# A change to a kernel

A Trainium2 kernel in raw Bass. Each change is traced through the code before it is run; then its result is given, and at the end why.

## The inputs

From the reference program:

~~~python
kernel_name = 'mk_lm_tower_d1_tok_ids512_r4_483175'
~~~

The reference program's inputs, by name, type and shape:

~~~text
x: int32 [2, 1024]
L0_tok_emb_table: float32 [125, 128]
L0_tok_conv_w: float32 [128, 4, 2]
L0_attn_Wq: float32 [512, 128]
L0_attn_Wk: float32 [512, 128]
L0_attn_Wv: float32 [512, 128]
L0_attn_Wo: float32 [128, 512]
L0_ffn_ln_g: float32 [128]
L0_ffn_ln_b: float32 [128]
L0_ffn_attn_w: float32 [128, 128]
L0_ffn_attn_b: float32 [128]
L0_ffn_gate_w: float32 [8, 128]
L0_ffn_fc1_w: float32 [8, 512, 128]
L0_ffn_fc1_b: float32 [8, 512]
L0_ffn_fc2_w: float32 [8, 128, 512]
L0_ffn_fc2_b: float32 [8, 128]
L0_ffn_next_w: float32 [128, 128]
L0_ffn_next_b: float32 [128]
~~~

## The kernel

This version passes the check below. Parts that the changes do not touch are left out, as marked.

~~~python
from contextlib import ExitStack
import concourse.bass as bass
from concourse import mybir
F32 = mybir.dt.float32
F32R = mybir.dt.float32r
BF16 = mybir.dt.bfloat16
I32 = mybir.dt.int32
ALU = mybir.AluOpType
ACT = mybir.ActivationFunctionType
AX = mybir.AxisListType
C = 128
B, S = 2, 1024
HEADS, D = 8, 64
PAIRS = HEADS // 2
STEPS = B * PAIRS
CHUNK = 128
NCH = B * S // CHUNK
KCH = S // CHUNK
GROUP = 4
NG = NCH // GROUP
E, HID = 8, 512
HC = HID // 128
TAPS = 2
EPS = 1e-5
SCALE = float(D) ** -0.5
BANK = 512
SLOTS = 3
QUARTERS = 4
POOL_ADDS = 6
def prologue_order():
    return [("q",), ("k",)] + [("max", h, qc) for h in range(2) for qc in range(KCH)] + [("rows",)]
def step_order(prepare):
    maxes = [("max", h, qc) for h in range(2) for qc in range(KCH)]
    between = {0: [("q",), ("k",)]}
    at = 0
    for kc, n in zip(range(1, KCH), (1, 3, 3, 3, 2, 2, 2)):
        between[kc] = maxes[at:at + n]
        at += n
    order = []
    for kc in range(KCH):
        extra = between[kc] if prepare else []
        order += [("exp", kc, 0)] + extra[:1] + [("exp", kc, 1)] + extra[1:]
        if kc:
            order.append(("pv", kc - 1))
    if prepare:
        order.append(("rows",))
    return order + [("pv", KCH - 1), ("den",)]
PROLOGUE = prologue_order()
ITEMS = len([i for i in step_order(True) if i[0] != "pv"])
assert ITEMS % SLOTS == 0
def numbered(prologue, prepare=True):
    n = 0
    for item in (PROLOGUE if prologue else step_order(prepare)):
        if item[0] == "pv":
            yield item, None
        else:
            yield item, n
            n += 1
def item_count(s, n):
    return n + 1 if s is None else s * ITEMS + (len(PROLOGUE) + n + 1)
def slot_of(s_prologue, n):
    return (n if s_prologue else len(PROLOGUE) + n) % SLOTS
def adds_before_reuse(kc):
    return kc - 1 if kc < 2 else max(kc - 2, 1)
def build(nc, x, emb, conv_w, wq, wk, wv, wo, ln_g, ln_b, attn_w, attn_b,
          fc1_w, fc1_b, fc2_w, fc2_b, next_w, next_b, out):
    VOCAB = emb.shape[0]
    with ExitStack() as ctx:
        def sem(name):
            return ctx.enter_context(nc.semaphore(name))
        def sb(name, shape, dt=F32, scope=ctx):
            return scope.enter_context(nc.sbuf_tensor(name, shape, dt))
        slots = [ctx.enter_context(nc.psum_tensor(f"slot{i}", [128, 2 * BANK], F32)) for i in range(SLOTS)]
        acc_o = ctx.enter_context(nc.psum_tensor("acc_o", [128, 2 * BANK], F32))
        def bank(k):
            t = slots[k // 2] if k < 2 * SLOTS else acc_o
            return t[:, (k % 2) * BANK:(k % 2 + 1) * BANK]
        ident = sb("ident", [128, 128])
        ones64 = sb("ones64", [128, D])
        iota_i = sb("iota_i", [128, 1], I32)
        iota_f = sb("iota_f", [128, 1])
        eps = sb("eps", [128, 1])
        group_mask = sb("group_mask", [128, 32])
        chunk_mask = sb("chunk_mask", [KCH, KCH, CHUNK], BF16)
        woT = sb("woT", [128, PAIRS, C])
# ... lines 86 to 91 left out
        residual = sb("residual", [128, NCH, C])
        attn_out = sb("attn_out", [128, STEPS, S])
        v_all = sb("v_all", [128, STEPS, KCH, 2 * D])
# ... lines 95 to 101 left out
            wvR = sb("wvR", [C, HEADS * D], F32R, front)
            wvL = sb("wvL", [C, HEADS * D], F32R, front)
            raw_small = sb("raw_small", [128, 2, C], F32, front)
            raw_bias = sb("raw_bias", [43, C], F32, front)
        with ExitStack() as att:
            sums = [sb(f"sums{h}", [128, S], F32, att) for h in range(2)]
            den_sb = sb("den_sb", [128, S], F32, att)
            o_sb = sb("o_sb", [128, S], F32, att)
            wqk = sb("wqk", [C, PAIRS, 2, 2 * D], F32, att)
            xR = sb("xR", [C, B * S], F32R, att)
            xL = sb("xL", [C, B * S], F32R, att)
            w_stR = sb("w_stR", [C, 2, 2 * D], F32R, att)
            w_stL = sb("w_stL", [C, 2, 2 * D], F32R, att)
            q_full = [[sb(f"q_full{p}{h}", [128, S], F32R, att) for h in range(2)] for p in range(2)]
            q_max = [[sb(f"q_max{p}{h}", [128, S], F32R, att) for h in range(2)] for p in range(2)]
            k_round = [[sb(f"k_round{p}{h}", [128, S], F32R, att) for h in range(2)] for p in range(2)]
            k_rest = [[sb(f"k_rest{p}{h}", [128, S], F32R, att) for h in range(2)] for p in range(2)]
# ... lines 119 to 133 left out
        h0 = flat[:, 0:NCH * C].rearrange("p (t c) -> p t c", c=C)
        x1 = flat[:, NCH * C:2 * NCH * C].rearrange("p (t c) -> p t c", c=C)
        PAD = 2 * NCH * C
# ... lines 137 to 141 left out
        FCN = E * HC * C
# ... lines 143 to 152 left out
        iota_cast, onehot_made, diag_made = sem("iota_cast"), sem("onehot_made"), sem("diag_made")
        turned, tables_sb, folded_ready, folded_sb = sem("turned"), sem("tables_sb"), sem("folded_ready"), sem("folded_sb")
        weights_sb, wv_rest, small_sb = sem("weights_sb"), sem("wv_rest"), sem("small_sb")
        conv_filled, h0_made, residual_made = sem("conv_filled"), sem("h0_made"), sem("residual_made")
        xt_filled, x_rounded, x_rest = sem("xt_filled"), sem("x_rounded"), sem("x_rest")
        v_filled, v_even_sb, v_odd_sb = sem("v_filled"), sem("v_even_sb"), sem("v_odd_sb")
        ln_stats, ln_aggr, ln_std, ln_rstd, ln_out = (sem(n) for n in ("ln_stats", "ln_aggr", "ln_std", "ln_rstd", "ln_out"))
        pads_made = sem("pads_made")
        filled = sem("filled")
        pv_done = sem("pv_done")
        exped = sem("exped")
        rounded = sem("rounded")
        split = sem("split")
        maxed = sem("maxed")
        rows_made = sem("rows_made")
        summed = [sem("summed_a"), sem("summed_b")]
        den_copied = sem("den_copied")
        o_copied = sem("o_copied")
        inverted = sem("inverted")
        normalised = sem("normalised")
        w_staged = sem("w_staged")
        v_staged = sem("v_staged")
        wo_filled, h1_made, nt_filled, normT_made = sem("wo_filled"), sem("h1_made"), sem("nt_filled"), sem("normT_made")
        xa_filled, xa_made = sem("xa_filled"), sem("xa_made")
        fct_filled, fct_even_sb, fct_odd_sb = sem("fct_filled"), sem("fct_even_sb"), sem("fct_odd_sb")
        hid_filled, hid_made, y_filled, y_made = sem("hid_filled"), sem("hid_made"), sem("y_filled"), sem("y_made")
        z_filled, z_biased, z_made, out_made = sem("z_filled"), sem("z_biased"), sem("z_made"), sem("out_made")
        def release(item, s, v):
            kind = item[0]
            if kind == "exp":
                return exped, s * 2 * KCH + (2 * item[1] + item[2] + 1)
            if kind in "qk":
                return split, v * 4 + (2 if kind == "q" else 4)
            if kind == "max":
                return maxed, v * 2 * KCH + (KCH * item[1] + item[2] + 1)
            if kind == "rows":
                return rows_made, v * 2 + 2
            return den_copied, s + 1
        out_d = out.rearrange("b (e p) c -> e p b c", p=CHUNK)
        block = ctx.enter_context(nc.Block())
        @block.sync
        def _(sp):
            for b in range(B):
                sp.dma_start(ids[:, b * S:(b + 1) * S], x[b:b + 1, :].partition_broadcast(VOCAB)
                             .rearrange("p a n -> p (a n)")).then_inc(ids_loaded, 16)
            sp.dma_start(raw_w[:, 2], wv.rearrange("(r p) c -> p r c", p=128)).then_inc(w_loaded, 16)
            sp.dma_start(raw_wo, wo.rearrange("c (r e) -> c r e", e=128)).then_inc(w_loaded, 16)
            sp.dma_start(raw_small[:, 0, :], attn_w).then_inc(small_loaded, 16)
            sp.dma_start(raw_small[:, 1, :], next_w).then_inc(small_loaded, 16)
            sp.dma_start(raw_bias[0:32, :], fc1_b.rearrange("e (r p) -> (e r) p", p=128)).then_inc(small_loaded, 16)
            sp.dma_start(raw_bias[32:40, :], fc2_b).then_inc(small_loaded, 16)
            for i, vec in enumerate((ln_g, ln_b, attn_b)):
                sp.dma_start(raw_bias[40 + i:41 + i, :], vec.rearrange("(a c) -> a c", a=1)).then_inc(small_loaded, 16)
            sp.dma_start(next_b_row[:, :], next_b.rearrange("(a c) -> a c", a=1).partition_broadcast(128)
                         .rearrange("p a c -> p (a c)")).then_inc(small_loaded, 16)
            sp.wait_ge(v_staged, STEPS)
            for e in range(0, E, 2):
                sp.dma_start(raw_fc1[:, e:e + 2], fc1_w[e:e + 2].rearrange("e (r p) c -> p e r c", p=128)).then_inc(fc_loaded, 16)
                sp.dma_start(raw_fc2[:, e:e + 2], fc2_w[e:e + 2].rearrange("e d (r c) -> d e r c", c=C)).then_inc(fc_loaded, 16)
            for e in range(E):
                sp.wait_ge(out_made, e + 1)
                sp.dma_start(out_d[e], out_sb[e % 2][:, :, :]).then_inc(out_stored[e % 2], 16)
            for stored in out_stored:
                sp.wait_ge(stored, 16 * E // 2)
        @block.tensor
        def _(pe):
# ... lines 219 to 233 left out
            pe.wait_ge(tables_sb, 2)
            pe.matmul(bank(7)[0:VOCAB, 0:TAPS * C], embT[:, :], convT[:, :], start=True, stop=True).then_inc(folded_ready, 1)
            pe.wait_ge(small_loaded, 16 * 8)
            for i in range(2):
                pe.transpose(bank(5)[:, i * C:(i + 1) * C], raw_small[:, i, :], ident[:, :])
            pe.transpose(bank(5)[:, 2 * C:2 * C + 43], raw_bias[:, :], ident[0:43, 0:43]).then_inc(turned, 1)
            def conv(g):
                if g == 0:
                    pe.wait_ge(folded_sb, 1)
                    pe.wait_ge(onehot_made, B + 1)
                    pe.wait_ge(weights_sb, 2)
                if g >= 2:
# ... lines 246 to 254 left out
            for g in range(NG):
                pe.wait_ge(ln_out, GROUP * (g + 1))
                if g == 0:
                    pe.wait_ge(weights_sb, 6)
# ... lines 259 to 268 left out
                for j in range(GROUP):
                    t = g * GROUP + j
                    if t >= 4:
                        pe.wait_ge((v_even_sb, v_odd_sb)[t % 2], (t - 4) // 2 + 1)
                    rows = slice(t * CHUNK, (t + 1) * CHUNK)
                    for i, (xs, ws) in enumerate(((xR, wvR), (xL, wvR), (xR, wvL))):
                        last = pe.matmul(bank(4 + t % 4), xs[:, rows], ws[:, :], start=(i == 0), stop=(i == 2))
                    last.then_inc(v_filled, 1)
            def prep_item(item, slot, p, v, token0):
                kind = item[0]
                if kind in "qk":
                    if kind == "q":
                        pe.wait_ge(w_staged, v * 2 + 2)
                    w = "qk".index(kind)
                    for half in range(2):
                        cols = bass.ds(token0 + half * BANK, BANK)
                        for i, (ws, xs) in enumerate(((w_stR, xR), (w_stL, xR), (w_stR, xL))):
                            last = pe.matmul(slot[:, half * BANK:(half + 1) * BANK], ws[:, w, :], xs[:, cols],
                                             start=(i == 0), stop=(i == 2))
                elif kind == "max":
                    _, h, qc = item
                    if h == 0 and qc == 0:
                        pe.wait_ge(split, v * 4 + 4)
                    for half in range(2):
                        cols = slice(half * BANK, (half + 1) * BANK)
                        last = pe.matmul(slot[:, cols], q_full[p][h][:, qc * CHUNK:(qc + 1) * CHUNK],
                                         k_round[p][h][:, cols], start=True, stop=True)
                else:
                    pe.wait_ge(maxed, v * 2 * KCH + 2 * KCH)
                    for h in range(2):
                        last = pe.transpose(slot[0:KCH, h * BANK:h * BANK + CHUNK], maxes[h][:, :], ident[:, :])
                last.then_inc(filled, 1)
            def pe_step(s, p, prepare, s_is_first=False):
# ... lines 302 to 309 left out
                for item, n in plan:
                    if n is None:
                        kc = item[1]
                        pe.wait_ge(exped, s * 2 * KCH + (2 * kc + 2))
                        if kc == 0:
                            pe.wait_ge(v_staged, s + 1)
                            if not s_is_first:
                                pe.wait_ge(o_copied, s)
                        for half in range(2):
                            cols = slice(half * BANK, (half + 1) * BANK)
                            for h in range(2):
                                last = pe.matmul(acc_o[h * D:(h + 1) * D, cols], v_st[p][:, kc, h * D:(h + 1) * D],
                                                 probs[h][kc % 2][:, cols], start=(kc == 0), stop=(kc == KCH - 1))
                        last.then_inc(pv_done, 1)
                        continue
                    slot = slots[slot_of(False, n)]
                    pe.wait_ge(*emptied[n])
                    emptied.append(release(item, s, v))
                    if item[0] == "exp":
# ... lines 329 to 332 left out
                        for i, (ks, qs) in enumerate(((k_round, q_full), (k_rest, q_max))):
                            for half in range(2):
                                cols = slice(half * BANK, (half + 1) * BANK)
                                last = pe.matmul(slot[:, cols], ks[p][h][:, keys], qs[p][h][:, cols],
                                                 start=(i == 0), stop=(i == 1))
                        last.then_inc(filled, 1)
                    elif item[0] == "den":
                        for h in range(2):
                            pe.wait_ge(summed[h], (s + 1) * (KCH - 1))
                        for half in range(2):
                            cols = slice(half * BANK, (half + 1) * BANK)
                            for h in range(2):
                                last = pe.matmul(slot[h * D:(h + 1) * D, cols], ones64[:, :], sums[h][:, cols],
                                                 start=True, stop=True)
                        last.then_inc(filled, 1)
                    else:
                        prep_item(item, slot, 1 - p, v, token0)
            pe.wait_ge(v_even_sb, NCH // 2)
            pe.wait_ge(v_odd_sb, NCH // 2)
            pe.wait_ge(pads_made, 1)
            emptied = []
# ... lines 354 to 363 left out
            def fct(k):
                if k >= 4:
                    pe.wait_ge((fct_even_sb, fct_odd_sb)[k % 2], (k - 4) // 2 + 1)
                pe.wait_ge(fc_loaded, 16 * 2 * E // 2)
                raw = raw_fc1 if k % 2 == 0 else raw_fc2
                for r in range(HC):
                    last = pe.transpose(bank(k % 4)[:, r * C:(r + 1) * C], raw[:, k // 2, r, :], ident[:, :])
                last.then_inc(fct_filled, 1)
            pe.wait_ge(o_copied, STEPS)
            pe.wait_ge(den_copied, STEPS)
            for g in range(NG):
                if g < NG // B:
                    pe.wait_ge(normalised, PAIRS)
                else:
                    if g == NG // B:
                        for k in range(4):
                            fct(k)
                    pe.wait_ge(normalised, STEPS)
                for j in range(GROUP):
                    b, kc = divmod(g * GROUP + j, KCH)
# ... lines 384 to 390 left out
            for g in range(NG):
                pe.wait_ge(ln_out, GROUP * (NG + 2 * g + 2))
                for j in range(GROUP):
                    last = pe.transpose(bank(4 + g)[:, j * CHUNK:(j + 1) * CHUNK], normed2[:, g * GROUP + j, :], ident[:, :])
# ... lines 395 to 403 left out
            def hidden(e):
                if e == 0:
                    pe.wait_ge(fct_even_sb, E)
                    pe.wait_ge(fct_odd_sb, E)
                    pe.wait_ge(xa_made, NG)
                if e >= SLOTS:
                    pe.wait_ge(hid_made, HC * (e - SLOTS + 1))
                toks = xaT[:, :].rearrange("c (b n) -> c b n", b=B)[:, :, e * CHUNK:(e + 1) * CHUNK]
                slot = slots[e % SLOTS][:, :].rearrange("p (r b n) -> p r b n", r=HC, b=B)
                for r in range(HC):
                    last = pe.matmul(slot[:, r], fc1T[:, e, r, :], toks, start=True, stop=True)
                last.then_inc(hid_filled, 1)
            def second(e):
                pe.wait_ge(hid_made, HC * (e + 1))
                if e >= 2:
                    pe.wait_ge(z_biased, e - 1)
                for r in range(HC):
                    last = pe.matmul(acc_o[:, (e % 2) * BANK:(e % 2) * BANK + B * CHUNK], fc2T[:, e, r, :],
                                     hidT[e % 2][:, r, :], start=(r == 0), stop=(r == HC - 1))
                last.then_inc(y_filled, 1)
            def third(e):
                pe.wait_ge(y_made, e + 1)
                for b in range(B):
                    o = (e % 2) * BANK + B * CHUNK + b * C
                    last = pe.matmul(acc_o[:, o:o + C], yT[e % 2][:, b * CHUNK:(b + 1) * CHUNK], next_wT,
                                     start=True, stop=True)
                last.then_inc(z_filled, 1)
# ... lines 431 to 438 left out
        def _(act):
# ... lines 440 to 443 left out
            for w in range(2):
                act.wait_ge(turned, 2 + w)
                src = bank(1 + w).rearrange("c (r n) -> c r n", n=128)
                act.copy(wqk[:, :, w, :], src).then_inc(weights_sb, 1)
            act.wait_ge(turned, 4)
            act.copy(wvR[:, :], bank(3)).then_inc(weights_sb, 2)
            act.wait_ge(turned, 5)
            act.copy(woT[:, :, :], bank(4).rearrange("p (r c) -> p r c", c=C)).then_inc(weights_sb, 2)
            def ln_sqrt(n):
                act.wait_ge(ln_aggr, GROUP * (n + 1))
                act.activation(std[:, :], mv[:, :, 1], ACT.Sqrt, bias=eps[:, 0:1]).then_inc(ln_std, 1)
            def relu(g):
                act.wait_ge(conv_filled, g + 1)
                act.activation(h0[:, g * GROUP:(g + 1) * GROUP, :],
                               bank(g % 2).rearrange("p (t c) -> p t c", c=C), ACT.Relu).then_inc(h0_made, 1)
# ... lines 459 to 461 left out
            for g in range(NG):
                ln_sqrt(g)
                act.wait_ge(xt_filled, g + 1)
                act.copy(xR[:, g * BANK:(g + 1) * BANK], bank(2 + g % 2)).then_inc(x_rounded, 1)
                if g + 2 < NG:
                    relu(g + 2)
                for j in range(0, GROUP, 2):
                    b, kc = divmod(g * GROUP + j, KCH)
                    act.wait_ge(v_filled, g * GROUP + j + 1)
                    act.copy(v_all[:, b * PAIRS:(b + 1) * PAIRS, kc, :],
                             bank(4 + j).rearrange("p (r d) -> p r d", r=PAIRS)).then_inc(v_even_sb, 1)
            def act_item(item, n, count, slot, p, s, first):
                kind = item[0]
                if kind == "exp":
                    _, kc, h = item
                    act.wait_ge(filled, count)
                    if not (first and kc < 2):
                        act.wait_ge(pv_done, s * KCH + (kc - 1))
                        act.wait_ge(summed[h], s * (KCH - 1) + adds_before_reuse(kc))
                    act.activation(probs[h][kc % 2][:, :], slot[:, :], ACT.Exp, scale=SCALE).then_inc(exped, 1)
                elif kind in "qk":
                    act.wait_ge(filled, count)
                    for h in range(2):
                        part = slot[h * D:(h + 1) * D, :]
                        tops = (q_full[p][h][0:D, :], q_max[p][h][0:D, :]) if kind == "q" else \
                            (k_round[p][h][0:D, :], k_round[p][h][D:128, :])
                        for top in tops:
                            act.copy(top, part).then_inc(rounded, 1)
                elif kind == "den":
                    act.wait_ge(pv_done, s * KCH + KCH)
                    if not first:
                        act.wait_ge(normalised, s)
                    act.copy(o_sb[:, :], acc_o[:, :]).then_inc(o_copied, 1)
                    act.wait_ge(filled, count)
                    act.copy(den_sb[:, :], slot[:, :]).then_inc(den_copied, 1)
            def act_step(s, p, prepare, first=False):
                for item, n in numbered(False, prepare):
                    if n is not None:
                        act_item(item, n, item_count(s, n), slots[slot_of(False, n)],
                                 p if item[0] == "exp" else 1 - p, s, first)
            act.wait_ge(pads_made, 1)
            for item, n in numbered(True):
                act_item(item, n, item_count(None, n), slots[slot_of(True, n)], 0, 0, True)
            act_step(0, 0, True, first=True)
            with act.Fori(1, STEPS - 2, 2) as it:
                act_step(it, 1, True)
                act_step(it + 1, 0, True)
            act_step(STEPS - 1, 1, False)
            def fct_copy(k):
                act.wait_ge(fct_filled, k + 1)
                act.copy(fc1T[:, k // 2, :, :], bank(k % 4).rearrange("p (r c) -> p r c", c=C)).then_inc(fct_even_sb, 1)
            def norm_t(g):
                act.wait_ge(nt_filled, g + 1)
                if g >= 2:
                    act.wait_ge(xa_filled, g - 1)
                act.activation(normT[g % 2][:, :], bank(4 + g), ACT.Identity, bias=b_col, scale=g_col).then_inc(normT_made, 1)
            def xa_copy(g):
                act.wait_ge(xa_filled, g + 1)
                act.activation(xaT[:, g * BANK:(g + 1) * BANK], bank(4 + g), ACT.Identity, bias=attn_b_col).then_inc(xa_made, 1)
            act.wait_ge(o_copied, STEPS)
            for what, i in (("ln", 0), ("fct", 0), ("fct", 2), ("ln", 1), ("fct", 4), ("fct", 6), ("nt", 0),
                            ("ln", 2), ("fct", 8), ("xa", 0), ("nt", 1), ("fct", 10),
# ... lines 524 to 548 left out
        def _(dve):
            dve.wait_ge(consts_made, 1)
            dve.tensor_copy(iota_f[:, :], iota_i[:, :]).then_inc(iota_cast, 1)
            dve.memset(onehot[:, :, 0:1], 0.0).then_inc(onehot_made, 1)
            dve.wait_ge(tables_loaded, 32)
            for t in range(TAPS):
                dve.tensor_tensor(conv_diag[:, t, :].rearrange("o (g i) -> o g i", i=4),
                                  conv_sb[:, :, t].unsqueeze(1).broadcast_to([C, 32, 4]),
                                  group_mask[:, :].unsqueeze(2).broadcast_to([C, 32, 4]), ALU.mult).then_inc(diag_made, 1)
            dve.wait_ge(iota_cast, 1)
            dve.wait_ge(ids_loaded, 16 * B)
            for b in range(B):
                dve.tensor_scalar(onehot[:, b, 1:S + 1], ids[:, b * S:(b + 1) * S], float(VOCAB - 1),
                                  iota_f[0:VOCAB, 0:1], ALU.min, ALU.is_equal).then_inc(onehot_made, 1)
            dve.wait_ge(turned, 1)
            dve.tensor_copy(embT[:, :], bank(0)[:, 0:VOCAB]).then_inc(tables_sb, 1)
# ... lines 565 to 567 left out
            dve.wait_ge(weights_sb, 4)
            dve.tensor_tensor(wvL[:, :], bank(3), wvR[:, :].bitcast(F32), ALU.subtract).then_inc(wv_rest, 1)
            dve.wait_ge(turned, 6)
            dve.tensor_copy(small[:, :], bank(5)[:, 0:2 * C + 43]).then_inc(small_sb, 1)
            def layernorm(n, src, dst):
                if n:
                    dve.wait_ge(ln_out, GROUP * n)
                for j in range(GROUP):
                    dve.bn_stats(stats[:, j, :], src[:, j, :]).then_inc(ln_stats, 1)
# ... lines 577 to 579 left out
                dve.wait_ge(ln_std, n + 1)
                dve.reciprocal(rstd[:, :], std[:, :]).then_inc(ln_rstd, 1)
                dve.wait_ge(ln_rstd, n + 1)
                for j in range(GROUP):
                    dve.tensor_scalar(dst[:, j, :], src[:, j, :], mv[:, j, 0:1], rstd[:, j:j + 1],
                                      ALU.subtract, ALU.mult).then_inc(ln_out, 1)
            for g in range(NG):
                own = slice(g * GROUP, (g + 1) * GROUP)
# ... lines 588 to 590 left out
                dve.tensor_tensor(xL[:, g * BANK:(g + 1) * BANK], bank(2 + g % 2),
                                  xR[:, g * BANK:(g + 1) * BANK].bitcast(F32), ALU.subtract).then_inc(x_rest, 1)
                for j in range(1, GROUP, 2):
                    b, kc = divmod(g * GROUP + j, KCH)
                    dve.wait_ge(v_filled, g * GROUP + j + 1)
                    dve.tensor_copy(v_all[:, b * PAIRS:(b + 1) * PAIRS, kc, :],
                                    bank(4 + j).rearrange("p (r d) -> p r d", r=PAIRS)).then_inc(v_odd_sb, 1)
            def stage_w(v):
                src = wqk[:, v % PAIRS, :, :]
                dve.tensor_copy(w_stR[:, :, :], src).then_inc(w_staged, 1)
                dve.wait_ge(w_staged, v * 2 + 1)
                dve.tensor_tensor(w_stL[:, :, :], src, w_stR[:, :, :].bitcast(F32), ALU.subtract).then_inc(w_staged, 1)
            def dve_item(item, count, slot, p, s, v, first):
                kind = item[0]
                if kind == "exp":
                    _, kc, h = item
                    if h == 1 and kc >= POOL_ADDS:
                        dve.wait_ge(exped, s * 2 * KCH + (2 * kc + 1))
                        dve.wait_ge(summed[0], s * (KCH - 1) + (kc - 1))
                        dve.tensor_tensor(sums[0][:, :], sums[0][:, :], probs[0][kc % 2][:, :], ALU.add).then_inc(summed[0], 1)
                elif kind in "qk":
                    for h in range(2):
                        part = slot[h * D:(h + 1) * D, :]
                        if kind == "q":
                            dve.wait_ge(rounded, v * 8 + (2 * h + 2))
                            dve.tensor_tensor(q_full[p][h][D:128, :], part, q_full[p][h][0:D, :].bitcast(F32),
                                              ALU.subtract).then_inc(split, 1)
                        else:
                            dve.wait_ge(rounded, v * 8 + (2 * h + 6))
                            dve.tensor_tensor(k_rest[p][h][0:D, :], part, k_round[p][h][0:D, :].bitcast(F32),
                                              ALU.subtract).then_inc(split, 1)
                elif kind == "max":
                    _, h, qc = item
                    dve.wait_ge(filled, count)
                    dve.reduce_max(maxes[h][:, qc:qc + 1], slot[:, :], AX.X).then_inc(maxed, 1)
                elif kind == "rows":
                    dve.wait_ge(filled, count)
                    for h in range(2):
                        dve.tensor_tensor(q_max[p][h][D:D + KCH, :].rearrange("c (a n) -> c a n", a=KCH),
                                          slot[0:KCH, h * BANK:h * BANK + CHUNK].unsqueeze(1)
                                          .broadcast_to([KCH, KCH, CHUNK]),
                                          chunk_mask[:, :, :], ALU.mult).then_inc(rows_made, 1)
            def invert(s, i):
                dve.wait_ge(den_copied, s + 1)
                cols = slice(i * S // QUARTERS, (i + 1) * S // QUARTERS)
                dve.reciprocal(den_sb[:, cols], den_sb[:, cols]).then_inc(inverted, 1)
            def dve_step(s, p, prepare, first=False):
                quarters = list(range(0 if first else QUARTERS))
                for item, n in numbered(False, prepare):
                    if quarters and item[0] == "exp" and item[2] == 1:
                        invert(s - 1, quarters.pop(0))
                    if n is not None:
                        dve_item(item, item_count(s, n), slots[slot_of(False, n)], 1 - p, s, s + 1, first)
                    if item == ("max", 0, 2):
                        stage_w(s + 2)
            dve.wait_ge(pads_made, 1)
            stage_w(0)
            for item, n in numbered(True):
                dve_item(item, item_count(None, n), slots[slot_of(True, n)], 0, 0, 0, True)
                if item == ("max", 0, 2):
                    stage_w(1)
            dve_step(0, 0, True, first=True)
            with dve.Fori(1, STEPS - 2, 2) as it:
                dve_step(it, 1, True)
                dve_step(it + 1, 0, True)
            dve_step(STEPS - 1, 1, False)
            for i in range(QUARTERS):
                invert(STEPS - 1, i)
            def fct_copy(k):
                dve.wait_ge(fct_filled, k + 1)
                dve.tensor_copy(fc2T[:, k // 2, :, :], bank(k % 4).rearrange("p (r c) -> p r c", c=C)).then_inc(fct_odd_sb, 1)
            for g in range(NG):
                own = slice(g * GROUP, (g + 1) * GROUP)
                dve.wait_ge(wo_filled, g + 1)
                dve.wait_ge(residual_made, NG)
                dve.tensor_tensor(residual[:, own, :], bank(4 + g).rearrange("p (t c) -> p t c", c=C),
                                  residual[:, own, :], ALU.add).then_inc(h1_made, 1)
                dve.wait_ge(h1_made, g + 1)
                layernorm(NG + 2 * g, residual[:, own, :], h1n[:, own, :])
# ... lines 670 to 672 left out
            for e in range(E + 1):
                if e < E:
                    dve.wait_ge(y_filled, e + 1)
                    dve.tensor_scalar(yT[e % 2][:, :], acc_o[:, (e % 2) * BANK:(e % 2) * BANK + B * CHUNK],
                                      fc2_b_col[:, e:e + 1], None, ALU.add).then_inc(y_made, 1)
                if e >= 1:
                    i = (e - 1) % 2
# ... lines 680 to 682 left out
                    dve.tensor_tensor(z_pre[i][:, :, :],
                                      acc_o[:, i * BANK + B * CHUNK:(i + 1) * BANK].rearrange("p (b c) -> p b c", b=B),
                                      next_b_row[:, :].unsqueeze(1).broadcast_to([128, B, C]), ALU.add).then_inc(z_biased, 1)
        @block.gpsimd
        def _(pool):
            pool.memset(ident[:, :], 0.0).then_inc(zeroed, 1)
            pool.memset(chunk_mask[:, :, :], 0.0).then_inc(zeroed, 1)
            pool.memset(group_mask[:, :], 1.0).then_inc(zeroed, 1)
            pool.memset(ones64[:, :], 1.0)
            pool.memset(eps[:, :], EPS)
            pool.iota(iota_i[:, :], pattern=[[0, 1]], base=0, channel_multiplier=1)
            pool.wait_ge(zeroed, 3)
            pool.affine_select(out=group_mask[:, :], in_=group_mask[:, :], compare_op=ALU.is_ge, fill=0.0, base=0,
                               pattern=[[-4, 32]], channel_multiplier=1).then_inc(zeroed, 1)
            pool.wait_ge(zeroed, 4)
# ... lines 698 to 702 left out
                               pattern=[[-1, KCH], [0, CHUNK]], channel_multiplier=1)
            for p in range(2):
                for h in range(2):
                    pool.memset(q_max[p][h][:, :].bitcast(F32), 0.0)
                    last = pool.memset(k_rest[p][h][:, :].bitcast(F32), 1.0)
            last.then_inc(pads_made, 1)
            def stage_v(v, p):
                pool.tensor_copy(v_st[p][:, :, :], v_all[:, v, :, :]).then_inc(v_staged, 1)
            for g in range(NG):
                own = slice(g * GROUP, (g + 1) * GROUP)
                pool.wait_ge(ln_out, GROUP * (g + 1))
                pool.wait_ge(onehot_made, B + 1)
                pool.tensor_tensor(residual[:, own, :], h0[:, own, :], x1[:, own, :], ALU.add).then_inc(residual_made, 1)
            pool.wait_ge(v_even_sb, NCH // 2)
            pool.wait_ge(v_odd_sb, NCH // 2)
            stage_v(0, 0)
            def normalise(s):
                pool.wait_ge(inverted, s * QUARTERS + QUARTERS)
                pool.tensor_tensor(attn_out[:, s, :], o_sb[:, :], den_sb[:, :], ALU.mult).then_inc(normalised, 1)
            def pool_step(s, p, prepare, first=False):
                for kc in range(1, KCH):
                    if kc == 6 and not first:
                        normalise(s - 1)
                    for h in range(2):
                        if h == 0 and kc >= POOL_ADDS:
                            continue
                        pool.wait_ge(exped, s * 2 * KCH + (2 * kc + h + 1))
                        if kc == 1 and not first:
                            pool.wait_ge(den_copied, s)
                        if kc > 1:
                            pool.wait_ge(summed[h], s * (KCH - 1) + (kc - 1))
                        before = probs[h][0] if kc == 1 else sums[h]
                        pool.tensor_tensor(sums[h][:, :], before[:, :], probs[h][kc % 2][:, :], ALU.add).then_inc(summed[h], 1)
                    if prepare and kc == 1:
                        if not first:
                            pool.wait_ge(pv_done, s * KCH)
                        stage_v(s + 1, 1 - p)
            pool_step(0, 0, True, first=True)
            with pool.Fori(1, STEPS - 2, 2) as it:
                pool_step(it, 1, True)
                pool_step(it + 1, 0, True)
            pool_step(STEPS - 1, 1, False)
            normalise(STEPS - 1)
            h1 = residual[:, :, :].rearrange("p (b e) c -> p b e c", b=B)
            for e in range(E):
                pool.wait_ge(z_made, e + 1)
                if e >= 2:
                    pool.wait_ge(out_stored[e % 2], 16 * (e // 2))
                pool.tensor_tensor(out_sb[e % 2][:, :, :], z_act[e % 2][:, :, :], h1[:, :, e, :], ALU.add).then_inc(out_made, 1)
_INS = ["x", "L0_tok_emb_table", "L0_tok_conv_w", "L0_attn_Wq", "L0_attn_Wk", "L0_attn_Wv", "L0_attn_Wo",
        "L0_ffn_ln_g", "L0_ffn_ln_b", "L0_ffn_attn_w", "L0_ffn_attn_b", "L0_ffn_fc1_w", "L0_ffn_fc1_b",
        "L0_ffn_fc2_w", "L0_ffn_fc2_b", "L0_ffn_next_w", "L0_ffn_next_b"]
_OUT = ((2, 1024, 128), "float32")
def kernel(**inputs):
# ... lines 757 to 761 left out
    for name in _INS:
        a = np.ascontiguousarray(inputs[name])
        arrays[f"in_{name}"] = a
        args.append(nc.dram_tensor(f"in_{name}", a.shape, mybir.dt.from_np(a.dtype), kind="ExternalInput").ap())
    args.append(nc.dram_tensor("out_h", _OUT[0], mybir.dt.from_np(np.dtype(_OUT[1])), kind="ExternalOutput").ap())
# ... lines 767 to 770 left out
~~~

## The check

Each version is built for the chip and then run in the instruction-level simulator with its race detector on. The run must end, and the outputs must be finite and agree with the reference within bounds. A version can fail by a data race, a semaphore race, a deadlock, NaN or inf, wrong values, a read of memory that it has not written, or a refusal by the build. The simulator fills memory that was never written with NaN and refuses most reads of bytes that still belong to an earlier tile.

## Change 1, to the kernel above

~~~diff
--- before.py
+++ after.py
@@ -25,8 +25,7 @@
 SCALE = float(D) ** -0.5
 BANK = 512
 SLOTS = 3
-QUARTERS = 4
-POOL_ADDS = 6
+POOL_ADDS = 4
 def prologue_order():
     return [("q",), ("k",)] + [("max", h, qc) for h in range(2) for qc in range(KCH)] + [("rows",)]
 def step_order(prepare):
@@ -76,7 +75,7 @@
             t = slots[k // 2] if k < 2 * SLOTS else acc_o
             return t[:, (k % 2) * BANK:(k % 2 + 1) * BANK]
         ident = sb("ident", [128, 128])
-        ones64 = sb("ones64", [128, D])
+        ones32 = sb("ones32", [128, 32])
         iota_i = sb("iota_i", [128, 1], I32)
         iota_f = sb("iota_f", [128, 1])
         eps = sb("eps", [128, 1])
@@ -105,7 +104,10 @@
             raw_bias = sb("raw_bias", [43, C], F32, front)
         with ExitStack() as att:
             sums = [sb(f"sums{h}", [128, S], F32, att) for h in range(2)]
-            den_sb = sb("den_sb", [128, S], F32, att)
+            den_sb = sb("den_sb", [128, BANK], F32, att)
+            den_flat = sb("den_flat", [128, 2 * S // 128], F32, att)
+            inv_flat = sb("inv_flat", [128, 2 * S // 128], F32, att)
+            inv_sb = sb("inv_sb", [128, S], F32, att)
             o_sb = sb("o_sb", [128, S], F32, att)
             wqk = sb("wqk", [C, PAIRS, 2, 2 * D], F32, att)
             xR = sb("xR", [C, B * S], F32R, att)
@@ -168,7 +170,10 @@
         summed = [sem("summed_a"), sem("summed_b")]
         den_copied = sem("den_copied")
         o_copied = sem("o_copied")
+        den_spread = sem("den_spread")
         inverted = sem("inverted")
+        inv_stored = sem("inv_stored")
+        inv_loaded = sem("inv_loaded")
         normalised = sem("normalised")
         w_staged = sem("w_staged")
         v_staged = sem("v_staged")
@@ -182,12 +187,13 @@
             if kind == "exp":
                 return exped, s * 2 * KCH + (2 * item[1] + item[2] + 1)
             if kind in "qk":
-                return split, v * 4 + (2 if kind == "q" else 4)
+                return split, v * 8 + (4 if kind == "q" else 8)
             if kind == "max":
                 return maxed, v * 2 * KCH + (KCH * item[1] + item[2] + 1)
             if kind == "rows":
                 return rows_made, v * 2 + 2
             return den_copied, s + 1
+        inv_dram = nc.dram_tensor("inv_scratch", [128, 2 * S // 128], F32, kind="Internal").ap()
         out_d = out.rearrange("b (e p) c -> e p b c", p=CHUNK)
         block = ctx.enter_context(nc.Block())
         @block.sync
@@ -205,10 +211,25 @@
                 sp.dma_start(raw_bias[40 + i:41 + i, :], vec.rearrange("(a c) -> a c", a=1)).then_inc(small_loaded, 16)
             sp.dma_start(next_b_row[:, :], next_b.rearrange("(a c) -> a c", a=1).partition_broadcast(128)
                          .rearrange("p a c -> p (a c)")).then_inc(small_loaded, 16)
+            def spread(s):
+                sp.wait_ge(den_copied, s + 1)
+                sp.dma_start(den_flat[:, :], den_sb[0:128:32, :]).then_inc(den_spread, 16)
+                sp.wait_ge(inverted, s + 1)
+                sp.dma_start(inv_dram[:, :], inv_flat[:, :]).then_inc(inv_stored, 16)
+                sp.wait_ge(inv_stored, s * 16 + 16)
+                for h in range(2):
+                    sp.dma_start(inv_sb[h * D:(h + 1) * D, :],
+                                 inv_dram[h * 64:(h + 1) * 64, :].rearrange("(a p) n -> a (p n)", a=1)
+                                 .partition_broadcast(D).rearrange("p a n -> p (a n)")).then_inc(inv_loaded, 16)
+            spread(0)
+            with sp.Fori(1, STEPS - 2, 2) as it:
+                spread(it)
+                spread(it + 1)
             sp.wait_ge(v_staged, STEPS)
             for e in range(0, E, 2):
                 sp.dma_start(raw_fc1[:, e:e + 2], fc1_w[e:e + 2].rearrange("e (r p) c -> p e r c", p=128)).then_inc(fc_loaded, 16)
                 sp.dma_start(raw_fc2[:, e:e + 2], fc2_w[e:e + 2].rearrange("e d (r c) -> d e r c", c=C)).then_inc(fc_loaded, 16)
+            spread(STEPS - 1)
             for e in range(E):
                 sp.wait_ge(out_made, e + 1)
                 sp.dma_start(out_d[e], out_sb[e % 2][:, :, :]).then_inc(out_stored[e % 2], 16)
@@ -288,7 +309,7 @@
                 elif kind == "max":
                     _, h, qc = item
                     if h == 0 and qc == 0:
-                        pe.wait_ge(split, v * 4 + 4)
+                        pe.wait_ge(split, v * 8 + 8)
                     for half in range(2):
                         cols = slice(half * BANK, (half + 1) * BANK)
                         last = pe.matmul(slot[:, cols], q_full[p][h][:, qc * CHUNK:(qc + 1) * CHUNK],
@@ -339,11 +360,11 @@
                     elif item[0] == "den":
                         for h in range(2):
                             pe.wait_ge(summed[h], (s + 1) * (KCH - 1))
-                        for half in range(2):
-                            cols = slice(half * BANK, (half + 1) * BANK)
-                            for h in range(2):
-                                last = pe.matmul(slot[h * D:(h + 1) * D, cols], ones64[:, :], sums[h][:, cols],
-                                                 start=True, stop=True)
+                        for h in range(2):
+                            for half in range(2):
+                                quad = 32 * (2 * h + half)
+                                last = pe.matmul(slot[quad:quad + 32, 0:BANK], ones32[:, :],
+                                                 sums[h][:, half * BANK:(half + 1) * BANK], start=True, stop=True)
                         last.then_inc(filled, 1)
                     else:
                         prep_item(item, slot, 1 - p, v, token0)
@@ -482,18 +503,15 @@
                 elif kind in "qk":
                     act.wait_ge(filled, count)
                     for h in range(2):
-                        part = slot[h * D:(h + 1) * D, :]
-                        tops = (q_full[p][h][0:D, :], q_max[p][h][0:D, :]) if kind == "q" else \
-                            (k_round[p][h][0:D, :], k_round[p][h][D:128, :])
-                        for top in tops:
-                            act.copy(top, part).then_inc(rounded, 1)
+                        act.copy((q_full if kind == "q" else k_round)[p][h][0:D, :],
+                                 slot[h * D:(h + 1) * D, :]).then_inc(rounded, 1)
                 elif kind == "den":
                     act.wait_ge(pv_done, s * KCH + KCH)
                     if not first:
                         act.wait_ge(normalised, s)
                     act.copy(o_sb[:, :], acc_o[:, :]).then_inc(o_copied, 1)
                     act.wait_ge(filled, count)
-                    act.copy(den_sb[:, :], slot[:, :]).then_inc(den_copied, 1)
+                    act.copy(den_sb[:, :], slot[:, 0:BANK]).then_inc(den_copied, 1)
             def act_step(s, p, prepare, first=False):
                 for item, n in numbered(False, prepare):
                     if n is not None:
@@ -609,16 +627,15 @@
                         dve.wait_ge(summed[0], s * (KCH - 1) + (kc - 1))
                         dve.tensor_tensor(sums[0][:, :], sums[0][:, :], probs[0][kc % 2][:, :], ALU.add).then_inc(summed[0], 1)
                 elif kind in "qk":
+                    whole = q_full if kind == "q" else k_round
                     for h in range(2):
                         part = slot[h * D:(h + 1) * D, :]
-                        if kind == "q":
-                            dve.wait_ge(rounded, v * 8 + (2 * h + 2))
-                            dve.tensor_tensor(q_full[p][h][D:128, :], part, q_full[p][h][0:D, :].bitcast(F32),
-                                              ALU.subtract).then_inc(split, 1)
-                        else:
-                            dve.wait_ge(rounded, v * 8 + (2 * h + 6))
-                            dve.tensor_tensor(k_rest[p][h][0:D, :], part, k_round[p][h][0:D, :].bitcast(F32),
-                                              ALU.subtract).then_inc(split, 1)
+                        top = whole[p][h][0:D, :].bitcast(F32)
+                        rest = q_full[p][h][D:128, :] if kind == "q" else k_rest[p][h][0:D, :]
+                        again = q_max[p][h][0:D, :] if kind == "q" else k_round[p][h][D:128, :]
+                        dve.wait_ge(rounded, v * 4 + (h + (1 if kind == "q" else 3)))
+                        dve.tensor_tensor(rest, part, top, ALU.subtract).then_inc(split, 1)
+                        dve.tensor_copy(again, top).then_inc(split, 1)
                 elif kind == "max":
                     _, h, qc = item
                     dve.wait_ge(filled, count)
@@ -630,20 +647,28 @@
                                           slot[0:KCH, h * BANK:h * BANK + CHUNK].unsqueeze(1)
                                           .broadcast_to([KCH, KCH, CHUNK]),
                                           chunk_mask[:, :, :], ALU.mult).then_inc(rows_made, 1)
-            def invert(s, i):
-                dve.wait_ge(den_copied, s + 1)
-                cols = slice(i * S // QUARTERS, (i + 1) * S // QUARTERS)
-                dve.reciprocal(den_sb[:, cols], den_sb[:, cols]).then_inc(inverted, 1)
+            def invert(s):
+                dve.wait_ge(den_spread, s * 16 + 16)
+                dve.reciprocal(inv_flat[:, :], den_flat[:, :]).then_inc(inverted, 1)
+            def stage_v(v, p):
+                dve.tensor_copy(v_st[p][:, :, :], v_all[:, v, :, :]).then_inc(v_staged, 1)
             def dve_step(s, p, prepare, first=False):
-                quarters = list(range(0 if first else QUARTERS))
                 for item, n in numbered(False, prepare):
-                    if quarters and item[0] == "exp" and item[2] == 1:
-                        invert(s - 1, quarters.pop(0))
+                    if item == ("pv", 0):
+                        if not first:
+                            invert(s - 1)
+                        if prepare:
+                            if not first:
+                                dve.wait_ge(pv_done, s * KCH)
+                            stage_v(s + 1, 1 - p)
                     if n is not None:
                         dve_item(item, item_count(s, n), slots[slot_of(False, n)], 1 - p, s, s + 1, first)
                     if item == ("max", 0, 2):
                         stage_w(s + 2)
             dve.wait_ge(pads_made, 1)
+            dve.wait_ge(v_even_sb, NCH // 2)
+            dve.wait_ge(v_odd_sb, NCH // 2)
+            stage_v(0, 0)
             stage_w(0)
             for item, n in numbered(True):
                 dve_item(item, item_count(None, n), slots[slot_of(True, n)], 0, 0, 0, True)
@@ -654,8 +679,7 @@
                 dve_step(it, 1, True)
                 dve_step(it + 1, 0, True)
             dve_step(STEPS - 1, 1, False)
-            for i in range(QUARTERS):
-                invert(STEPS - 1, i)
+            invert(STEPS - 1)
             def fct_copy(k):
                 dve.wait_ge(fct_filled, k + 1)
                 dve.tensor_copy(fc2T[:, k // 2, :, :], bank(k % 4).rearrange("p (r c) -> p r c", c=C)).then_inc(fct_odd_sb, 1)
@@ -688,7 +712,7 @@
             pool.memset(ident[:, :], 0.0).then_inc(zeroed, 1)
             pool.memset(chunk_mask[:, :, :], 0.0).then_inc(zeroed, 1)
             pool.memset(group_mask[:, :], 1.0).then_inc(zeroed, 1)
-            pool.memset(ones64[:, :], 1.0)
+            pool.memset(ones32[:, :], 1.0)
             pool.memset(eps[:, :], EPS)
             pool.iota(iota_i[:, :], pattern=[[0, 1]], base=0, channel_multiplier=1)
             pool.wait_ge(zeroed, 3)
@@ -706,19 +730,9 @@
                     pool.memset(q_max[p][h][:, :].bitcast(F32), 0.0)
                     last = pool.memset(k_rest[p][h][:, :].bitcast(F32), 1.0)
             last.then_inc(pads_made, 1)
-            def stage_v(v, p):
-                pool.tensor_copy(v_st[p][:, :, :], v_all[:, v, :, :]).then_inc(v_staged, 1)
-            for g in range(NG):
-                own = slice(g * GROUP, (g + 1) * GROUP)
-                pool.wait_ge(ln_out, GROUP * (g + 1))
-                pool.wait_ge(onehot_made, B + 1)
-                pool.tensor_tensor(residual[:, own, :], h0[:, own, :], x1[:, own, :], ALU.add).then_inc(residual_made, 1)
-            pool.wait_ge(v_even_sb, NCH // 2)
-            pool.wait_ge(v_odd_sb, NCH // 2)
-            stage_v(0, 0)
             def normalise(s):
-                pool.wait_ge(inverted, s * QUARTERS + QUARTERS)
-                pool.tensor_tensor(attn_out[:, s, :], o_sb[:, :], den_sb[:, :], ALU.mult).then_inc(normalised, 1)
+                pool.wait_ge(inv_loaded, s * 32 + 32)
+                pool.tensor_tensor(attn_out[:, s, :], o_sb[:, :], inv_sb[:, :], ALU.mult).then_inc(normalised, 1)
             def pool_step(s, p, prepare, first=False):
                 for kc in range(1, KCH):
                     if kc == 6 and not first:
@@ -733,10 +747,6 @@
                             pool.wait_ge(summed[h], s * (KCH - 1) + (kc - 1))
                         before = probs[h][0] if kc == 1 else sums[h]
                         pool.tensor_tensor(sums[h][:, :], before[:, :], probs[h][kc % 2][:, :], ALU.add).then_inc(summed[h], 1)
-                    if prepare and kc == 1:
-                        if not first:
-                            pool.wait_ge(pv_done, s * KCH)
-                        stage_v(s + 1, 1 - p)
             pool_step(0, 0, True, first=True)
             with pool.Fori(1, STEPS - 2, 2) as it:
                 pool_step(it, 1, True)
~~~

### Trace

1. The hunks, in diff order.
- Constants: `QUARTERS` goes and `POOL_ADDS` becomes 4.
- `ones64` becomes `ones32` [128, 32].
- `den_sb` shrinks to [128, 512]. `den_flat` and `inv_flat` [128, 16] and `inv_sb` [128, 1024] are new.
- Semaphores `den_spread`, `inv_stored` and `inv_loaded` are new.
- `release` for q/k uses `v * 8 + 4` or `+ 8`. `inv_dram` is a new DRAM scratch.
- SP gains `spread(s)`: three DMA stages per step, with a loop.
- PE: the max wait becomes `v * 8 + 8`. The den matmuls write four quadrants of one bank.
- ACT: one copy per head for q/k, and den copies one bank.
- DVE: the second q/k copy moves here, `invert` is one reciprocal, and `stage_v` moves here.
- Pool: `stage_v`, the residual loop and its waits go, and `normalise` reads `inv_sb`.

2. q/k counts. ACT now increments `rounded` 2 times for q and 2 for k, so 4 per v. DVE waits `v * 4 + (h + 1)` or `v * 4 + (h + 3)`: for v=0 this gives 1, 2, 3, 4, and for v=5 it gives 21 to 24. DVE increments `split` twice per head, so 4 after q and 8 after k. `release` and the PE wait both match at v=0 (8) and v=7 (64). `again` reads `top`, which ACT has written and whose count is already awaited. Its destination `q_max[p][h][0:D]` or `k_round[p][h][D:128]` was last read by PE in the step before. The q fill follows those matmuls on PE, ACT waits on `filled` and DVE waits on ACT. The Trainium skill's page on TensorE says that matmuls start and complete in program order, so that order holds.

3. Split of the adds. Pool skips h=0 for kc 4 to 7 and makes kc 1 to 3. DVE makes h=0 at kc 4 to 7, waiting `summed[0]` at `s * 7 + 3` first, which Pool's third add reaches. Each later add waits on the count before it. Seven increments per step still result, so the PE wait `(s + 1) * (KCH - 1)` is met. ACT's reuse of `probs[0]` at kc=6 waits for `s * 7 + 4`, which is DVE's kc=4 add. That add sits at `("exp", 4, 1)`, before any item that depends on exp 6. No cycle appears.

4. The denominator. The four matmuls write `slot[quad:quad + 32, 0:BANK]` with quad 0, 32, 64, 96. M=32 at each start partition is a legal column tile, and 512 fp32 is one bank. Each has `start=True`. Could one clear another's bits? The zero region is bank by quadrant and the quadrants differ; nothing accumulates either. `sums[h]` is [128, 1024], and half 0 and 1 are taken in turn, so rows 0, 32, 64, 96 of `den_sb` hold (h0, half 0), (h0, half 1), (h1, half 0), (h1, half 1).

5. The spread. `den_sb[0:128:32, :]` is 4 × 512 = 2048 elements and `den_flat` is 128 × 16 = 2048. Read in order, h0 fills rows 0 to 63 and h1 rows 64 to 127, which agrees with `inv_dram[h * 64:(h + 1) * 64, :]`, 1024 values per head broadcast over 64 partitions. The shapes of the first DMA differ while the counts agree. Whether the builder takes [4, 512] into [128, 16] is not shown, so a small doubt about a refusal remains. The leading source step is on dim 0, so no later dim walks partitions.

6. Order around the spread. SP waits `den_copied` s+1, and DVE waits `den_spread` at `s * 16 + 16`. SP waits `inverted` s+1, then the store's full 16, then issues two loads that together give 32 per step. Pool waits `s * 32 + 32`, that is 32 for s=0 and 256 for s=7, the full sum of both loads. Reuse: ACT writes `o_sb` and `den_sb` in step s only after `normalised` s, which implies that both loads of s-1 landed and that Pool has read `inv_sb` and `o_sb`. Thus `den_flat`, `inv_flat`, `inv_dram` and `inv_sb` are each free before their next writer. The SP part between steps only waits for `v_staged` 8, which DVE reaches in step 6, before `spread(7)`.

7. `stage_v` on DVE. `stage_v(0, 0)` waits for 8 of `v_even_sb` and of `v_odd_sb`; the printed increments give those. In step s, at `("pv", 0)`, DVE waits `pv_done` at `s * KCH` and copies into `v_st[1 - p]`. PE needs `v_staged` s+1 at its pv 0 in step s, made in step s-1. For s=1, `invert(0)` waits on SP's transfer of step 0, which hangs on ACT's den of step 0; that precedes ACT's step 1. No circle. The last copy is `stage_v(7, 1)` in step 6, total 8.

8. The block removed from Pool. It held these waits and work: `pool.wait_ge(ln_out, GROUP * (g + 1))`, `pool.wait_ge(onehot_made, B + 1)`, `pool.tensor_tensor(residual[:, own, :], h0[:, own, :], x1[:, own, :], ALU.add).then_inc(residual_made, 1)`, the `v_even_sb` and `v_odd_sb` waits, and `stage_v(0, 0)`. The last three come back on DVE. Does the residual add come back? Among the added lines none names `residual`, `residual_made`, `h0` or `x1`. The hunk offsets agree with each other throughout (706 to 730, then 733 to 747), so there is no added line outside the printed hunks.

9. Who still needs it? DVE in the tail runs, for g=0, `dve.wait_ge(wo_filled, g + 1)` then `dve.wait_ge(residual_made, NG)` with NG=4, and then reads `residual[:, own, :]`. In the kernel before, the Pool loop gave 1 per g for g = 0 to 3, exactly 4. Now no printed line increments `residual_made`, and its value stays 0. Could a left-out line raise it? The passing kernel's printed loop already gives the whole count of 4, and the only left-out stretches are unchanged; the verdict rests on the printed lines. DVE stops there for good.

10. What hangs with it. `h1_made` is never raised, so `layernorm(4, ...)` is never run, PE stops at `pe.wait_ge(ln_out, GROUP * (NG + 2 * g + 2))`, that is 24 for g=0, and ACT's later normalising has nothing to read. Pool waits `z_made` 1, and SP waits `out_made` 1. All engines stand. `residual` also never gets its sum, but the wait stands in front of the read, so DVE does not reach it.

11. Ranking. The attention steps trace clean, with a small doubt about the builder's view of the [4, 512] to [128, 16] transfer, and one about the hidden part of `pe_step`. The missing producer of `residual_made` is certain on every schedule: the wait for 4 never ends after the last attention step. The forecast is a deadlock.

Verdict before the run: it deadlocks (chance of passing: 3 in 100).

### Result

The version deadlocked.

~~~text
DeadlockException: Deadlock detected!
simulate(): machine quiescent with 20 timeline(s) still parked — deadlock:
  core 0 I-121: parked on SemWait { wait: SyncWait { sync_type: semaphore, id: 168, ant_name: Some("out_made"), wait_mode: sem_ge_imm, wait_value: Some(1), wait_reg: None }, receive_overhead_ns: 0 }
  core 0 I-1362: parked on SemWait { wait: SyncWait { sync_type: semaphore, id: 159, ant_name: Some("fct_even_sb"), wait_mode: sem_ge_imm, wait_value: Some(1), wait_reg: None }, receive_overhead_ns: 12 }
  core 0 I-2089: parked on SemWait { wait: SyncWait { sync_type: semaphore, id: 129, ant_name: Some("ln_aggr"), wait_mode: sem_ge_imm, wait_value: Some(20), wait_reg: None }, receive_overhead_ns: 8 }
[cut]
~~~

## Trying a fix

Steps 8 and 9 found the fault. In the cut message, `ln_aggr` 20 is ACT's `ln_sqrt(4)`, behind DVE's unmet `residual_made` 4. `out_made` 1 is SP; `fct_even_sb` 1 fits PE's `fct(4)`, likely called in left-out lines, not step 10's `ln_out` 24.

~~~diff
--- before.py
+++ after.py
@@ -731,4 +731,9 @@
                     last = pool.memset(k_rest[p][h][:, :].bitcast(F32), 1.0)
             last.then_inc(pads_made, 1)
+            for g in range(NG):
+                own = slice(g * GROUP, (g + 1) * GROUP)
+                pool.wait_ge(ln_out, GROUP * (g + 1))
+                pool.wait_ge(onehot_made, B + 1)
+                pool.tensor_tensor(residual[:, own, :], h0[:, own, :], x1[:, own, :], ALU.add).then_inc(residual_made, 1)
             def normalise(s):
                 pool.wait_ge(inv_loaded, s * 32 + 32)
~~~

Four adds on Pool raise `residual_made` to 4 and write `residual` before DVE reads it. Their waits need only the front's layernorms and one-hot rows, so no circle forms. `stage_v` stays on DVE and no longer follows these adds; that would matter only if `v_st`, allocated in left-out lines, shared bytes with `h0` or `x1`. A race or a wrong value hidden behind the deadlock remains possible, but the run had already reached the tail. Chance of passing: 87 in 100.

The patched version failed with a data race.

~~~text
RaceCondition: Single-core race (core 0)
WRITE(fc2T) without proper synchronization with prior op READ(o_sb) which is Pool instruction #115, but this WRITE is only synchronized with Pool instructions through #114.
Prior Instruction I-3301 :  PL TensorTensor wait:S[inv_loaded]>=256 out=[dt.float32@attn_out_set+7168:[[8192, 128], [1, 1024]]] in=[dt.float32@o_sb_set:[[1024, 128], [1, 1024]], dt.float32@inv_sb_set:[[1024, 128], [1, 1024]]] op=AluOpType.mult  update:S[normalised]++1
Current Instruction I-2846 : DVE TensorCopy wait:S[fct_filled]>=2 out=[dt.float32@fc2T_set:[[4096, 128], [1, 512]]] in=[dt.float32@slot0_set+512:[[1024, 128], [1, 512]]]  update:S[fct_odd_sb]++1
~~~

### A second try, on top of the first

The first fault is gone: the machine now passes the `residual_made` wait, and a race that the deadlock hid shows. The prior op, Pool's `normalise(7)` (`inv_loaded` 256), reads `o_sb`; the current op, DVE's `fct_copy(1)` (`fct_filled` 2), overwrites those bytes through `fc2T`. Before the change, `sums` (2048 words), `den_sb` and `o_sb` filled 4096 words. Now `sums`, 512, 16, 16 and 1024 put `o_sb` at words 3616 to 4640 of that list; `fc2T` likely begins at 4096, after the 4096 words of `fc1T`, where `wqk` stood. PE runs `fct(0)` to `fct(3)` ahead of `pe.wait_ge(normalised, STEPS)`, so `fct_filled` 2 carries no order after `normalise(7)`. A repair can supply that order at DVE's write; a wait there leaves PE's early transposes alone. For k of 4 and above, PE's wait already precedes the fill.

~~~diff
--- before.py
+++ after.py
@@ -683,4 +683,5 @@
             def fct_copy(k):
                 dve.wait_ge(fct_filled, k + 1)
+                dve.wait_ge(normalised, STEPS)
                 dve.tensor_copy(fc2T[:, k // 2, :, :], bank(k % 4).rearrange("p (r c) -> p r c", c=C)).then_inc(fct_odd_sb, 1)
             for g in range(NG):
~~~

`normalised` reaches 8 only when `normalise(7)` has read `o_sb` and `inv_sb`, and Pool's wait on both loads orders the earlier uses of `inv_flat` and `den_flat` too. No circle forms: `normalise(7)` needs from DVE only `invert(7)`, which stands before the tail. The early `fc1T` copies likely land on `sums`, which PE has finished reading. Another tail buffer moved onto live bytes by the longer list is the remaining risk. Chance of passing: 84 in 100.

The patched version passed the check.

The run passes with both patches; it was not run on a chip. They cure both faults: the adds return, and `o_sb` is read before `fc2T` overwrites it. The wait gives up overlap of `normalise(7)` with DVE's first two `fct_copy` calls. PE's fills could move behind its own wait instead.

The start of `fc2T` at 4096 was a guess. For k of 4 and above the `fct` calls stand in left-out lines; their waits on `fct_even_sb` and `fct_odd_sb` need copies of earlier fills, so they must follow the four printed calls and the `normalised` wait directly behind those.

## Why change 1 failed

The rule comes from the code: a wait needs increments that reach its value. Pool's loop, one increment per g, supplied them before the change. The Trainium skill, on debugging hangs, names unsatisfiable semaphore waits as a usual cause, so a chip would hang too (not run).

The second fault has another rule: a buffer in SBUF that takes over another's bytes may be written by a compute instruction only after the last reads and writes of them are known to be done. Before the change no such order was needed between these two, likely because the early copies landed beyond `o_sb`; the longer buffer list moved it under them.

The trace in hindsight. The forecast of a deadlock was right, with the right cause. Steps 8 and 9 decided it.

Step 10 is false where it says "PE stops at `pe.wait_ge(ln_out, GROUP * (NG + 2 * g + 2))`, that is 24 for g=0": PE was parked earlier, as the first try says.

The trace missed the second fault. Step 1 lists the new buffer sizes, and step 6 follows reuse from one attention step to the next, but no step asks which tail buffers take over those bytes afterwards. Left-out lines hold the allocation of `fc2T`, so the printed lines alone could show only the shift.

The doubt in step 5 about [4, 512] into [128, 16] is settled for the build and simulator: the kernel was built, and the patched version, which keeps the transfer, passes.

To carry over. When work moves from one engine to another and a block is deleted, list every semaphore the block incremented and find each remaining wait on it. Here `stage_v` was moved, but the `residual` loop beside it was lost. When buffers in a scope change size, check as well which later buffers now share their bytes, and what orders those writes after the last reads and writes of the earlier buffers.
